# A change to a kernel

A Trainium2 kernel in raw Bass. Each change is traced through the code before it is run; then its result is given, and at the end why.

## The inputs

The reference program's inputs, by name, type and shape:

~~~text
x: float32 [2, 64, 1024]
ctx_4096: float32 [2, 1024, 1024]
L0_xattn_x1_scale: float32 [1]
L0_xattn_x1_zp: float32 [1]
L0_xattn_x2_scale: float32 [1]
L0_xattn_x2_zp: float32 [1]
L0_attn_wq: float32 [1024, 1024]
L0_attn_bq: float32 [1024]
L0_attn_wk: float32 [1024, 256]
L0_attn_bk: float32 [256]
L0_attn_wv: float32 [1024, 256]
L0_attn_bv: float32 [256]
L0_ffn_A: float32 [64, 16, 1024]
L0_ffn_B: float32 [64, 1024, 16]
L0_ffn_Wr: float32 [64, 1024]
L1_xattn_affine_w: float32 [16]
L1_xattn_affine_b: float32 [1]
L1_attn_Wq: float32 [1024, 1024]
L1_attn_Wk: float32 [1024, 256]
L1_attn_Wv: float32 [1024, 256]
L1_attn_Wo: float32 [1024, 1024]
L1_ffn_route_w: float32 [8, 1024]
L1_ffn_A: float32 [8, 16, 1024]
L1_ffn_Bw: float32 [8, 1024, 16]
~~~

## The kernel

This version passes the check below. Parts that the changes do not touch are left out, as marked.

~~~python
from contextlib import ExitStack
import numpy as np
import concourse.bass as bass
from concourse import mybir
F32 = mybir.dt.float32
BF16 = mybir.dt.bfloat16
U32 = mybir.dt.uint32
ALU = mybir.AluOpType
ACT = mybir.ActivationFunctionType
AX = mybir.AxisListType
P = 128
NB = 2
S = 64
D = 1024
KT = D // P
HALF = 512
H, KV, DH = 32, 8, 32
DKV = KV * DH
NPTS = 1024
NN = 16
TILES = NB * NPTS // P
# ... lines 22 to 26 left out
SCALING0 = 2.0
QMAX = 255.0
QMID = 128.0
MAGIC = 12582912.0
# ... lines 31 to 37 stand in the diff
C_ALL = 289
def shape_constants():
    c = np.zeros((P, C_ALL), np.float32)
    c[:, C_ID:C_ID + P] = np.eye(P, dtype=np.float32)
    half = DH // 2
    inv = (1.0 / np.float32(10000.0) ** (np.arange(half, dtype=np.float32) / np.float32(half))).astype(np.float32)
    pos = (np.arange(P) % S).astype(np.float32)
    ang = (pos[:, None] * inv[None, :]).astype(np.float32)
    c[:, C_COS:C_COS + DH] = np.tile(np.cos(ang), (1, 2))
    c[:, C_SIN:C_SIN + DH] = np.concatenate([-np.sin(ang), np.sin(ang)], axis=1)
    c[:, C_MASK:C_MASK + S] = np.where(np.arange(S)[None, :] <= pos[:, None], 0.0, MASKED)
    c[:, C_IOTA:C_IOTA + HI] = np.arange(HI)
    c[:, C_PCOL] = np.arange(P)
    f = np.arange(P) % S
    for b in range(NB):
        for j in range(4):
            c[:, C_SELJ + 4 * b + j] = (np.arange(P) // S == b) & (f % 4 == j)
    c[:, C_SELK:C_SELK + NN] = (f // 4)[:, None] == np.arange(NN)[None, :]
    return c
def build(nc, A, out):
    with ExitStack() as ctx:
        sems = {}
        def sem(name):
            if name not in sems:
                sems[name] = ctx.enter_context(nc.semaphore(name))
            return sems[name]
        def sb(name, shape, dt=F32):
            return ctx.enter_context(nc.sbuf_tensor(name, shape, dt))
        ring = sb("ring", [P, 4 * 2048])
        arc = sb("arc", [P, 8192])
        ard = sb("ard", [P, 8192])
        are = sb("are", [P, 12288])
        x = sb("x", [P, D])
        xn = sb("xn", [P, D])
        xnT = sb("xnT", [P, D])
        bufX = sb("bufX", [P, 2048])
        bufY = sb("bufY", [P, 2048])
        bufZ = sb("bufZ", [P, 1280])
        vsb = sb("vsb", [P, NB, DKV])
        hioh = sb("hioh", [P, TILES * NN, HI], BF16)
        knn_d = sb("knn_d", [P, NPTS])
        knn_rows = sb("knn_rows", [P, 2 * NPTS])
        wrT = sb("wrT", [P, KT, EXPERTS])
# ... lines 81 to 87 stand in the diff
        sden = sb("sden", [P, H])
        v8 = sb("v8", [P, 4, 8])
        idx = sb("idx", [P, TILES, NN], U32)
        lohi = sb("lohi", [P, P], U32)
        lof = sb("lof", [P, P])
        loT = sb("loT", [P, P], BF16)
        rt = sb("rt", [P, 6 * EXPERTS])
        tbl = bufZ[:, 0:192].rearrange("p (t c) -> p t c", t=3)
        tpart = sb("tpart", [P, 3, 64], BF16)
        wsel = sb("wsel", [P, 24])
        veps = sb("veps", [P, 1])
        bperm = sb("bperm", [P, 2 * HALF])
        onesr = bufY[0:1, 1536:1536 + P]
        xout = bufX[:, 0:D]
        ident = cst[:, C_ID:C_ID + P]
        cosb = cst[:, C_COS:C_COS + DH]
        sinb = cst[:, C_SIN:C_SIN + DH]
        maskb = cst[:, C_MASK:C_MASK + S]
# ... lines 106 to 108 left out
        r1, r2, d1, d2, ss = (sc2[:, i:i + 1] for i in range(5))
        dist_ps = ctx.enter_context(nc.psum_tensor("dist_ps", [P, NPTS], F32))
        bank = [dist_ps[:, 0:HALF], dist_ps[:, HALF:NPTS]] + [
            ctx.enter_context(nc.psum_tensor(f"bank{i}", [P, HALF], F32))[:, :] for i in range(2, 8)]
        c2 = arc[:, :].bitcast(BF16).rearrange("p (b k n) -> p b k n", b=NB, k=KT)
        BT = arc[:, :].rearrange("p (c n) -> p c n", c=KT)
        Wo = arc[:, :].rearrange("p (k n) -> p k n", k=KT)
        AT = ard[:, :].rearrange("p (k n) -> p k n", k=KT)
        Wq1 = ard[:, :].rearrange("p (k n) -> p k n", k=KT)
        W0 = are[:, :].rearrange("p (k n) -> p k n", k=KT)
        Wkv1 = are[:, 8192:12288].rearrange("p (k n) -> p k n", k=KT)
# ... lines 120 to 126 left out
        c1T = xnT[:, :].bitcast(BF16).rearrange("p (k b m) -> p k b m", k=KT, b=NB)
        xnTk = xnT[:, :].rearrange("p (k m) -> p k m", k=KT)
# ... lines 129 to 133 left out
        gcopy = [bufZ[:, 256 + HALF * i:256 + HALF * (i + 1)] for i in range(2)]
        masked = [bufX[:, HALF * i:HALF * (i + 1)] for i in range(4)]
# ... lines 136 to 143 left out
        w1T = knn_rows[:, 0:KT * (EXP1 + P)].rearrange("p (k n) -> p k n", k=KT)
        def layer_weights(l):
            if l == 0:
                return (lambda k, h: W0[:, k, h * HALF:(h + 1) * HALF], lambda k: W0[:, k, D:D + DKV],
                        lambda k: W0[:, k, D + DKV:D + 2 * DKV])
            return (lambda k, h: Wq1[:, k, h * HALF:(h + 1) * HALF], lambda k: Wkv1[:, k, 0:DKV],
# ... lines 150 to 157 left out
        def _(sp):
# ... lines 159 to 214 left out
            load(Wo, A["L1_attn_Wo"].rearrange("(k p) n -> p k n", p=P), "ld_wo")
# ... lines 216 to 219 left out
        def _(pe):
            mm, tp = nc.tensor.matmul, nc.tensor.transpose
            def dist(t):
                b, u, n4 = t // 8, (t // 4) % 2, t % 4
                if t == 0:
                    pe.wait_ge(sem("ld_knn"), 8 * 16)
                if t:
                    pe.wait_ge(sem("dist_free"), t)
                q = knn_L[:, b, :].rearrange("r (u i n) -> r u n i", u=2, n=4)[:, u, n4, :]
                for h in range(2):
                    m = mm(bank[h][:, :], q, knn_R[:, b, h * HALF:(h + 1) * HALF], start=True, stop=True)
                m.then_inc(sem("dist_ready"), 1)
            def transpose_x(n):
                for h in range(2):
                    pe.wait_ge(sem("xn_ready"), 2 * NORM_OF[n] + h + 1)
                    for k in range(4 * h, 4 * h + 4):
                        m = tp(bank[2 + h][:, (k % 4) * P:(k % 4 + 1) * P], xn[:, k * P:(k + 1) * P], ident)
                    m.then_inc(sem("xnT_filled"), 1)
            def prep(g, bk):
# ... lines 239 to 243 left out
                for q in range(4):
                    if g < 16:
                        k, c = 2 * j + q // 2, q % 2
                        src = slot[s][:, c * D + k * P:c * D + (k + 1) * P]
                    else:
                        o = (g % 2) * HALF + q * P
                        src = permuted[(g - 16) // 2][:, o:o + P]
                    m = tp(bank[bk][:, q * P:(q + 1) * P], src, ident)
                m.then_inc(sem("prep_filled"), 1)
            def preps(first, n, banks):
                for i in range(n):
                    if i >= len(banks):
                        pe.wait_ge(sem("prep_evac"), first + i - len(banks) + 1)
                    prep(first + i, banks[i % len(banks)])
            def qkv(l, at):
                wq, wk, wv = layer_weights(l)
                groups = [(bank[4], lambda k: wq(k, 0), 0, HALF, "q_filled", "ld_wq"),
                          (bank[5], lambda k: wq(k, 1), HALF, HALF, "q_filled", "ld_wq"),
                          (bank[6][:, 0:DKV], wk, D, DKV, "k_filled", "ld_wk"),
                          (bank[7][:, 0:DKV], wv, D + DKV, DKV, "qkv_done", "ld_wv")]
                for g, (o, w, k0, n, filled, loaded) in enumerate(groups):
                    if l == 0:
                        mm(o, onesr[:, :], bias[:, k0:k0 + n], start=True, stop=False)
                    pe.wait_ge(sem(loaded), 16 * (l + 1))
                    for k in range(KT):
                        if (g, k) in at:
                            dist(at[g, k])
                        m = mm(o, xnTk[:, k, :], w(k), start=(l == 1 and k == 0), stop=(k == KT - 1))
                    m.then_inc(sem(filled), 1)
# ... lines 273 to 278 stand in the diff
                    pe.wait_ge(sem("ld_wr"), 16)
                    for k in range(KT):
                        m = tp(bank[4][:, k * EXPERTS:(k + 1) * EXPERTS], wrraw[:, k * P:(k + 1) * P],
                               ident[0:EXPERTS, 0:EXPERTS])
                    m.then_inc(sem("wrT_filled"), 1)
                    dist(7)
                    preps(*prep_a)
                    pe.wait_ge(sem("prep_evac"), prep_a[0] + prep_a[1])
                pe.wait_ge(sem("rope_done"), 3 * (l + 1))
                for h in range(2):
                    for c in range(4):
                        m = tp(bank[2 + h][:, c * P:(c + 1) * P], bufX[:, (4 * h + c) * P:(4 * h + c + 1) * P], ident)
                    m.then_inc(sem("qT_filled"), 1)
                for a in range(2):
                    m = tp(bank[6][:, a * P:(a + 1) * P], bufX[:, D + a * P:D + (a + 1) * P], ident)
                m.then_inc(sem("kT_filled"), 1)
                pe.wait_ge(sem("qkT_ready"), 3 * (l + 1))
                def scores(r):
                    for a in range(2):
                        for j in range(4):
                            for b in range(NB):
                                m = mm(bank[2 + r][S * b:S * b + S, (4 * a + j) * S:(4 * a + j + 1) * S],
                                       qT[32 * r:32 * r + 32, 4 * a + j, S * b:S * b + S],
                                       kTt[32 * r:32 * r + 32, a, S * b:S * b + S], start=True, stop=True)
                    m.then_inc(sem("scores_filled"), 1)
                def probs_transposed(r):
                    pe.wait_ge(sem("probs_ready"), 4 * l + r + 1)
                    for c in range(4):
                        m = tp(bank[2 + r][:, c * P:(c + 1) * P], bufY[:, r * HALF + c * P:r * HALF + (c + 1) * P], ident)
                    m.then_inc(sem("PT_filled"), 1)
                for r in range(3):
                    scores(r)
                if l == 0:
                    scores(3)
                    dist(8)
                    pe.wait_ge(sem("v_ready"), 4)
                    preps(*prep_b)
                    dist(9)
# ... lines 317 to 322 left out
                for r in range(4):
                    if r < 3:
                        probs_transposed(r + 1)
                    pe.wait_ge(sem("PT_ready"), 4 * l + r + 1)
                    for c in range(4):
                        g = 4 * (c // 2) + r
# ... lines 329 to 345 stand in the diff
                    for h in range(2):
                        m = mm(bank[4 + 2 * b + h][:, :], c1T[:, k, b, :], c2[:, b, k, h * HALF:(h + 1) * HALF],
                               start=(k == 0), stop=(k == KT - 1))
                if i % 4 == 3:
                    m.then_inc(sem("xattn0_filled"), 1)
            dist(2)
            transpose_x(1)
            pe.wait_ge(sem("xnT_ready"), 6)
            pe.wait_ge(sem("ld_bias"), 48)
            attention(0, {(0, 1): 3, (0, 6): 4, (1, 1): 5, (2, 1): 6}, (0, 8, (2, 3)), (8, 8, (6, 7)))
            dist(10)
            preps(16, 8, (2, 3, 4, 5))
            pe.wait_ge(sem("prep_evac"), 24)
            transpose_x(2)
            transpose_low(0)
            pe.wait_ge(sem("xnT_ready"), 8)
            for k in range(KT):
                m = mm(bank[6][:, 0:EXPERTS], xnTk[:, k, :], wrT[:, k, :], start=(k == 0), stop=(k == KT - 1))
            m.then_inc(sem("route_filled"), 1)
            for h in range(2):
                for k in range(KT):
                    if k == 2:
                        dist(11 + h)
                    m = mm(bank[4 + h][:, :], xnTk[:, k, :], AT[:, k, h * HALF:(h + 1) * HALF],
                           start=(k == 0), stop=(k == KT - 1))
# ... lines 371 to 377 stand in the diff
                for c in range(4):
                    m = tp(bank[2 + h][:, c * P:(c + 1) * P], xn[:, (4 * h + c) * P:(4 * h + c + 1) * P], ident)
                m.then_inc(sem("hgT_filled"), 1)
# ... lines 381 to 388 stand in the diff
            pe.wait_ge(sem("lo_ready"), 2)
            tp(bank[0][:, P:2 * P], lof[:, :], ident).then_inc(sem("loT_filled"), 1)
            pe.wait_ge(sem("ld_f1"), 48)
            for h in range(2):
                for k in range(4):
                    m = tp(bank[2 + h][:, k * P:(k + 1) * P], a1raw[:, (4 * h + k) * P:(4 * h + k + 1) * P], ident)
                m.then_inc(sem("f1_filled"), 1)
            for h in range(2):
                pe.wait_ge(sem("perm_ready"), 9)
                for i in range(4):
                    m = tp(bank[4 + h][:, i * P:(i + 1) * P], permuted[8][:, (4 * h + i) * P:(4 * h + i + 1) * P], ident)
# ... lines 400 to 402 left out
            for hi in range(HI):
                m = mm(bank[6][:, 8 * hi:8 * hi + 8], xn[:, hi * LO:(hi + 1) * LO], wsel[:, 16:24], start=True, stop=True)
            m.then_inc(sem("table_filled"), 1)
            for k in range(KT):
                m = tp(bank[7][:, k * EXP1:(k + 1) * EXP1], rwraw[:, k * P:(k + 1) * P], ident[0:EXP1, 0:EXP1])
# ... lines 408 to 410 left out
            for g in range(TILES):
# ... lines 412 to 414 left out
                if g >= 4:
                    pe.wait_ge(sem("gather_copied") if g % 2 else sem("gather_masked"), g // 2 - 1)
                for kk in range(NN):
                    blk = (g % 8) * NN + kk
                    for part in range(3):
# ... lines 420 to 446 stand in the diff
            for k in range(KT):
                m = mm(bank[6][:, 0:EXP1 + P], xnTk[:, k, :], w1T[:, k, :], start=(k == 0), stop=(k == KT - 1))
            m.then_inc(sem("h1_filled"), 1)
            pe.wait_ge(sem("wh_ready"), 1)
            tp(bank[7][:, 0:P], xn[:, 0:P], ident).then_inc(sem("whT_filled"), 1)
            pe.wait_ge(sem("whT_ready"), 1)
            for h in range(2):
                mm(bank[4 + h][:, :], xnTk[:, 0, :], BT1[:, h * HALF:(h + 1) * HALF], start=True, stop=True)\
                    .then_inc(sem("ffn1_filled"), 1)
        @block.scalar
        def _(act):
            cp = nc.scalar.copy
# ... lines 459 to 462 left out
            def permute(u):
# ... lines 464 to 469 left out
                cp(permuted[u].rearrange("p (i k r) -> p i k r", i=8, k=8), src).then_inc(sem("perm_ready"), 1)
            def evac_preps(first, n, banks):
                for i in range(n):
                    g, bk = first + i, banks[i % len(banks)]
                    act.wait_ge(sem("prep_filled"), g + 1)
                    s, j = (g // 4) % 4, g % 4
                    if g < 16:
                        dst = AT[:, 2 * j:2 * j + 2, 256 * s:256 * s + 256]
                        src = bank[bk][:, :].rearrange("p (k n) -> p k n", k=2)
                    else:
                        dst = BT[:, 2 * s + j // 2, (j % 2) * HALF:(j % 2 + 1) * HALF]
                        src = bank[bk][:, :]
                    cp(dst, src).then_inc(sem("prep_evac"), 1)
            def attention(l, prep_a, prep_b):
                if prep_a:
                    act.wait_ge(sem("wrT_filled"), 1)
                    cp(wrT[:, :, :].rearrange("p k e -> p (k e)"), bank[4][:, :]).then_inc(sem("wrT_ready"), 1)
                    evac_preps(*prep_a)
                act.wait_ge(sem("qkv_done"), l + 1)
                for b in range(NB):
                    for dup in range(2):
                        cp(vsb[S * dup:S * dup + S, b, :], bank[7][S * b:S * b + S, 0:DKV]).then_inc(sem("v_ready"), 1)
                for h in range(2):
                    act.wait_ge(sem("qT_filled"), 2 * l + h + 1)
                    cp(bufZ[:, h * HALF:(h + 1) * HALF], bank[2 + h][:, :]).then_inc(sem("qkT_ready"), 1)
                act.wait_ge(sem("kT_filled"), l + 1)
                cp(bufZ[:, D:D + 2 * P], bank[6][:, 0:2 * P]).then_inc(sem("qkT_ready"), 1)
                def exponentials(r):
                    act.wait_ge(sem("scores_shifted"), 4 * l + r + 1)
                    p = bufY[:, r * HALF:(r + 1) * HALF]
                    nc.scalar.activation(p, p, ACT.Exp, scale=ATTN_SCALE).then_inc(sem("probs_ready"), 1)
                def evac_probs(r):
                    act.wait_ge(sem("PT_filled"), 4 * l + r + 1)
                    cp(bufX[:, r * HALF:(r + 1) * HALF], bank[2 + r][:, :]).then_inc(sem("PT_ready"), 1)
                exponentials(0)
                exponentials(1)
                if l == 0:
                    exponentials(2)
                    exponentials(3)
                    evac_preps(*prep_b)
                    for r in range(4):
                        evac_probs(r)
                else:
                    for r in range(2):
                        evac_probs(r)
                        exponentials(2 + r)
                    evac_probs(2)
                    evac_probs(3)
# ... lines 518 to 520 left out
            for i, n in enumerate(("L0_xattn_x1_scale", "L0_xattn_x1_zp", "L0_xattn_x2_scale", "L0_xattn_x2_zp")):
# ... lines 522 to 525 left out
            for n, (o, w) in (("L0_attn_bq", (0, D)), ("L0_attn_bk", (D, DKV)), ("L0_attn_bv", (D + DKV, DKV))):
                load(bufY[0:1, o:o + w], A[n].unsqueeze(0), "ld_bias")
# ... lines 528 to 531 left out
            for h in range(2):
                act.wait_ge(sem("xnT_filled"), h + 1)
                for b in range(NB):
                    src = bank[2 + h][:, :].rearrange("p (k m) -> p k m", k=4)[:, :, S * b:S * b + S]
                    cp(c1T[:, 4 * h:4 * h + 4, b, S * b:S * b + S], src).then_inc(sem("xnT_ready"), 1)
            for i in range(2, 8):
                scale_ctx(i)
            for b in range(NB):
                act.wait_ge(sem("xattn0_filled"), b + 1)
                o, s = S * b, S * (1 - b)
                for h in range(2):
                    nc.scalar.activation(bufX[o:o + S, h * HALF:(h + 1) * HALF], bank[4 + 2 * b + h][s:s + S, :],
                                         ACT.Copy, scale=sc2[s:s + S, 2:3]).then_inc(sem("colsum_ready"), 1)
            act.wait_ge(sem("xattn0_filled"), 2)
            def evac_stage(n):
                for h in range(2):
                    act.wait_ge(sem("xnT_filled"), 2 * n + h + 1)
                    cp(xnT[:, h * HALF:(h + 1) * HALF], bank[2 + h][:, :]).then_inc(sem("xnT_ready"), 1)
            evac_stage(1)
            attention(0, (0, 8, (2, 3)), (8, 8, (6, 7)))
            for u in range(4):
                permute(u)
            evac_preps(16, 8, (2, 3, 4, 5))
            evac_stage(2)
            act.wait_ge(sem("loT_filled"), 1)
            cp(loT[:, :], bank[7][:, P:2 * P]).then_inc(sem("loT_ready"), 1)
            act.wait_ge(sem("route_top"), 1)
            nc.scalar.activation(rt[:, 256:320], rt[:, 0:64], ACT.Exp, bias=rstd[:, 2:3]).then_inc(sem("route_exp"), 1)
            for u in range(4, 8):
                permute(u)
            evac_preps(24, 8, (2, 3))
            for h in range(2):
                act.wait_ge(sem("hgT_filled"), h + 1)
                cp(xnT[:, h * HALF:(h + 1) * HALF], bank[2 + h][:, :]).then_inc(sem("hgT_ready"), 1)
# ... lines 566 to 569 left out
            cp(loT[:, :], bank[0][:, P:2 * P]).then_inc(sem("loT_ready"), 1)
            act.wait_ge(sem("dist_ready"), TILES)
            for h in range(2):
                act.wait_ge(sem("f1_filled"), h + 1)
                cp(w1T[:, 4 * h:4 * h + 4, EXP1:EXP1 + P], bank[2 + h][:, :].rearrange("p (k n) -> p k n", k=4))\
                    .then_inc(sem("f1_evac"), 1)
            act.wait_ge(sem("tile_done"), TILES)
            for h in range(2):
                act.wait_ge(sem("f1_filled"), h + 3)
# ... lines 579 to 585 stand in the diff
                cp(gcopy[p % 2], bank[3 + 2 * (p % 2)][:, :]).then_inc(sem("gather_copied"), 1)
            evac_stage(3)
# ... lines 588 to 594 stand in the diff
        @block.vector
        def _(dve):
            v = nc.vector
            chain = [0]
            def link(ins):
                chain[0] += 1
                ins.then_inc(sem("dve_chain"), 1)
# ... lines 602 to 609 stand in the diff
                for h in range(2):
                    c = slice(h * HALF, (h + 1) * HALF)
                    ins = v.tensor_scalar(xn[:, c], x[:, c], mv[:, 0:1], rstd[:, 0:1], ALU.subtract, ALU.mult)
                    if n:
                        ins.then_inc(sem("xn_ready"), 1)
                return ins
# ... lines 616 to 635 left out
            def high_parts(b):
                ib = idx[:, 8 * b:8 * b + 8, :].rearrange("p t k -> p (t k)")
                link(v.tensor_scalar(lohi[:, :], ib, 7, None, ALU.logical_shift_right))
                link(v.tensor_tensor(hioh[:, P * b:P * b + P, :], lohi[:, :].unsqueeze(2).to_broadcast([P, P, HI]),
                                     iota8.unsqueeze(1).to_broadcast([P, P, HI]), ALU.is_equal))
            def onehot(q):
                b, c = q // 4, q % 4
                dve.wait_ge(sem("lo_bcast"), q + 1)
                a = LOb[b][:, 4096 * c:4096 * c + 4096]
                v.tensor_scalar(a, a, pcol, None, ALU.is_equal).then_inc(sem("onehot_ready"), 1)
            def round_ctx(i):
                dve.wait_ge(sem("ctx_scaled"), i + 1)
                v.tensor_scalar(slot[i % 4], slot[i % 4], QMAX, MAGIC, ALU.min, ALU.add).then_inc(sem("ctx_rounded"), 1)
            def rope(src, lo, g):
                hd, nr = DH // 2, src.shape[1] // (g * DH)
                ps = src.rearrange("p (r j d) -> p r j d", j=g, d=DH)
                flat, prod = bufX[:, lo:lo + nr * g * DH], bufZ[:, lo:lo + nr * g * DH]
                dst = flat.rearrange("p (j r d) -> p r j d", j=g, d=DH)
                a = prod.rearrange("p (j r d) -> p r j d", j=g, d=DH)
                def table(t, w):
                    return t.unsqueeze(1).unsqueeze(1).to_broadcast([P, nr, g, w])
                v.tensor_tensor(a, ps, table(cosb, DH), ALU.mult)
                v.tensor_tensor(dst[:, :, :, 0:hd], ps[:, :, :, hd:DH], table(sinb[:, 0:hd], hd), ALU.mult)
                link(v.tensor_tensor(dst[:, :, :, hd:DH], ps[:, :, :, 0:hd], table(sinb[:, hd:DH], hd), ALU.mult))
                v.tensor_tensor(flat, flat, prod, ALU.add).then_inc(sem("rope_done"), 1)
            def attention(l, mid, late):
                for h in range(2):
                    dve.wait_ge(sem("q_filled"), 2 * l + h + 1)
                    rope(bank[4 + h], h * HALF, 4)
                    for t in mid[h]:
                        neighbours(t)
                dve.wait_ge(sem("k_filled"), l + 1)
                rope(bank[6][:, 0:DKV], D, 1)
                for t in mid[2]:
                    neighbours(t)
                smv = smx[:, :].rearrange("p (a r j) -> p r a j", a=2, r=4)
                sdv = sden[:, :].rearrange("p (a r j) -> p r a j", a=2, r=4)
                for r in range(4):
                    dve.wait_ge(sem("scores_filled"), 4 * l + r + 1)
                    ps = bank[2 + r][:, :].rearrange("p (c m) -> p c m", c=8)
                    pd = bufY[:, r * HALF:(r + 1) * HALF].rearrange("p (c m) -> p c m", c=8)
                    mx = rt[:, 8 * r:8 * r + 8]
                    if l:
                        link(v.tensor_tensor(pd, ps, maskb.unsqueeze(1).to_broadcast([P, 8, S]), ALU.add))
                        ps = pd
                    link(v.tensor_reduce(mx, ps, AX.X, ALU.max))
                    v.tensor_tensor(pd, ps, mx.unsqueeze(2).to_broadcast([P, 8, S]), ALU.subtract)\
                        .then_inc(sem("scores_shifted"), 1)
                if late:
                    neighbours(late[0])
                    low_parts(0)
                    high_parts(0)
                for r in range(4):
                    dve.wait_ge(sem("probs_ready"), 4 * l + r + 1)
                    ins = v.tensor_reduce(sdv[:, r], bufY[:, r * HALF:(r + 1) * HALF].rearrange("p (a j m) -> p a j m", a=2, j=4),
                                          AX.X, ALU.add)
                link(ins)
# ... lines 693 to 708 stand in the diff
            link(v.tensor_scalar(pts[:, 2, :], left[:, 2, :], -0.5, None, ALU.mult))
            link(v.tensor_copy(ptp[:, 0], pts[:, :, :]))
            link(v.tensor_tensor(left[:, :, :], pts[:, :, :], ptp[:, 0], ALU.subtract))
            link(v.tensor_copy(ptp[:, 1], left[:, :, :]))
# ... lines 713 to 716 left out
            def quantiser():
                dve.wait_ge(sem("ld_scal"), 64)
                v.reciprocal(sc2[:, 0:1], s1).then_inc(sem("scal_ready"), 1)
                v.reciprocal(sc2[:, 1:2], s2).then_inc(sem("scal_ready"), 1)
                v.tensor_scalar(sc2[:, 2:3], z1, -1.0, QMID, ALU.mult, ALU.add).then_inc(sem("scal_ready"), 1)
                v.tensor_scalar(sc2[:, 3:4], z2, -1.0, QMID, ALU.mult, ALU.add).then_inc(sem("scal_ready"), 1)
                v.tensor_tensor(sc2[:, 4:5], s1, s2, ALU.mult).then_inc(sem("scal_ready"), 1)
                dve.wait_ge(sem("scal_ready"), 5)
            dve.wait_ge(sem("ld_x"), 16)
            statistics(0)
            link(statistics(1))
            link(normalise(0, quantiser))
            link(v.tensor_scalar(xn[:, :], xn[:, :], r1, z1, ALU.mult, ALU.add))
# ... lines 730 to 740 stand in the diff
            link(v.tensor_tensor(wsel[:, 0:16], cst[:, C_SELK:C_SELK + NN], scal[:, 4:20], ALU.mult))
# ... lines 742 to 750 stand in the diff
                for h in range(2):
                    dve.wait_ge(sem("colsum_ready"), 2 * b + h + 1)
                    ins = v.scalar_tensor_tensor(out=bufX[o:o + S, D + h * HALF:D + (h + 1) * HALF],
                                                 in0=bank[4 + 2 * b + h][o:o + S, :], scalar=sc2[o:o + S, 7:8],
                                                 in1=bufX[o:o + S, h * HALF:(h + 1) * HALF], op0=ALU.add, op1=ALU.add)
                    if b:
                        link(ins)
                        xs = x[:, h * HALF:(h + 1) * HALF]
                        link(v.scalar_tensor_tensor(out=xs, in0=bufX[:, D + h * HALF:D + (h + 1) * HALF], scalar=ss,
                                                    in1=xs, op0=ALU.mult, op1=ALU.add))
                        ins = statistics(h)
            link(ins)
# ... lines 763 to 773 stand in the diff
            link(v.tensor_copy(s, bank[6][:, 0:EXPERTS]))
            link(v.max(v8[:, 2, :], s))
            link(v.match_replace(s1_, v8[:, 2, :], s, LOWEST))
            v.tensor_scalar(rstd[:, 2:3], v8[:, 2, 0:1], -1.0, None, ALU.mult).then_inc(sem("route_top"), 1)
# ... lines 778 to 782 left out
            link(v.tensor_tensor(G, ex, sel, ALU.mult))
            link(v.tensor_reduce(sc2[:, 9:10], G, AX.X, ALU.add))
            link(v.reciprocal(sc2[:, 10:11], sc2[:, 9:10]))
            link(v.tensor_scalar(sc2[:, 11:12], sc2[:, 10:11], SCALING0, None, ALU.mult))
            for h in range(2):
# ... lines 788 to 790 left out
                v.tensor_tensor(xn[:, h * HALF:(h + 1) * HALF].rearrange("p (e r) -> p e r", r=RANK),
                                bank[4 + h][:, :].rearrange("p (e r) -> p e r", r=RANK),
                                G[:, 32 * h:32 * h + 32].unsqueeze(2).to_broadcast([P, 32, RANK]), ALU.mult)\
# ... lines 794 to 798 left out
            for h in range(2):
                dve.wait_ge(sem("ffn0_filled"), h + 1)
                xv = x[:, :].rearrange("p (q i) -> p i q", i=8)[:, 4 * h:4 * h + 4, :]
                ins = v.scalar_tensor_tensor(out=xv, in0=bank[6 + h][:, :].rearrange("p (i q) -> p i q", i=4),
                                             scalar=sc2[:, 11:12], in1=xv, op0=ALU.mult, op1=ALU.add)
                link(ins)
                ins = statistics(h, xv)
                if h == 0:
                    onehot(0)
# ... lines 808 to 813 stand in the diff
            link(v.tensor_copy(tpart[:, 0, :], tbl[:, 0, :]))
            link(v.tensor_tensor(tbl[:, 1, :], tbl[:, 0, :], tpart[:, 0, :], ALU.subtract))
# ... lines 816 to 843 stand in the diff
                xs = x[:, h * HALF:(h + 1) * HALF]
                ins = v.scalar_tensor_tensor(out=xs, in0=bank[h][:, :], scalar=scal[:, 20:21], in1=xs, op0=ALU.add, op1=ALU.add)
                link(ins)
# ... lines 847 to 857 stand in the diff
            dve.wait_ge(sem("h1_filled"), 1)
            lg = rt[:, 0:8]
            link(v.tensor_copy(lg, bank[6][:, 0:EXP1]))
            link(v.max(v8[:, 2, :], lg))
            link(v.max_index(idx[:, 0, 0:8], v8[:, 2, :], lg))
            link(v.tensor_copy(rt[:, 8:9], idx[:, 0, 0:1]))
            link(v.tensor_scalar(rt[:, 16:24], iota8, rt[:, 8:9], v8[:, 2, 0:1], ALU.is_equal, ALU.mult))
            dve.wait_ge(sem("xnT_ready"), 12)
            v.tensor_tensor(xn[:, 0:P].rearrange("p (e r) -> p e r", r=RANK),
                            bank[6][:, EXP1:EXP1 + P].rearrange("p (e r) -> p e r", r=RANK),
                            rt[:, 16:24].unsqueeze(2).to_broadcast([P, EXP1, RANK]), ALU.mult).then_inc(sem("wh_ready"), 1)
            xo = xout.rearrange("p (q i) -> p i q", i=8)
            for h in range(2):
                dve.wait_ge(sem("ffn1_filled"), h + 1)
                xv = x[:, :].rearrange("p (q i) -> p i q", i=8)[:, 4 * h:4 * h + 4, :]
                v.tensor_tensor(xo[:, 4 * h:4 * h + 4, :], bank[4 + h][:, :].rearrange("p (i q) -> p i q", i=4), xv, ALU.add)\
                    .then_inc(sem("out_ready"), 1)
        @block.gpsimd
        def _(pool):
# ... lines 877 to 882 left out
            def power(n):
                pool.wait_ge(sem("stats_ready"), n + 1)
                g.tensor_scalar(veps[:, :], mv[:, 1:2], EPS, None, ALU.add).then_inc(sem("veps_ready"), 1)
                pool.wait_ge(sem("veps_ready"), n + 1)
                g.tensor_tensor(rstd[:, 0:1], veps[:, :], rstd[:, 1:2], ALU.pow).then_inc(sem("rstd_ready"), 1)
            def broadcast_low(q):
                b, c = q // 4, q % 4
                pool.wait_ge(sem(f"row_done{b}"), 16)
                a = LOb[b][:, 4096 * c:4096 * c + 4096]
                g.partition_broadcast(a, a[0:1, :], P).then_inc(sem("lo_bcast"), 1)
            power(0)
            for i in range(8):
                pool.wait_ge(sem("ctx_rounded"), i + 1)
                b, kp = i // 4, i % 4
                g.tensor_scalar(c2[:, b, 2 * kp:2 * kp + 2, :].rearrange("p k n -> p (k n)"), slot[i % 4], 1.0,
                                -(MAGIC + QMID), ALU.mult, ALU.add).then_inc(sem("c2_ready"), 1)
            power(1)
            power(2)
# ... lines 901 to 907 stand in the diff
                    pool.wait_ge(sem("gather_done"), 2 * p - 2)
                g.tensor_tensor(masked[2 + p % 2].rearrange("p (k j h) -> p k j h", k=NN, j=4),
# ... lines 910 to 917 stand in the diff
        "L0_attn_wq", "L0_attn_bq", "L0_attn_wk", "L0_attn_bk", "L0_attn_wv", "L0_attn_bv",
        "L0_ffn_A", "L0_ffn_B", "L0_ffn_Wr", "L1_xattn_affine_w", "L1_xattn_affine_b",
        "L1_attn_Wq", "L1_attn_Wk", "L1_attn_Wv", "L1_attn_Wo", "L1_ffn_route_w", "L1_ffn_A", "L1_ffn_Bw"]
def kernel(**inputs):
# ... lines 922 to 929 left out
    out = nc.dram_tensor("out", (NB, S, D), F32, kind="ExternalOutput").ap()
# ... lines 931 to 933 left out
~~~

## The check

Each version is built for the chip and then run in the instruction-level simulator with its race detector on. The run must end, and the outputs must be finite and agree with the reference within bounds. A version can fail by a data race, a semaphore race, a deadlock, NaN or inf, wrong values, a read of memory that it has not written, or a refusal by the build. The simulator fills memory that was never written with NaN and refuses most reads of bytes that still belong to an earlier tile. The race detector takes semaphore waits and drains, with what follows from them, as order. Queue order serves between TensorE's matmuls and transposes, except in the row-tile case below; on another engine it does not order a compute instruction's write after an earlier compute instruction's read, whatever the distance. It also counts as data races, when nothing orders them, two engines on one PSUM bank and 32-partition quadrant, reads included; two matmuls from different row tiles of one tiling mode into one bank and quadrant; and two Pool instructions in which different Q7 cores both read or both write the same 16 partitions, the cores being counted from each operand's start partition. A wait on an engine's compute instruction covers its earlier compute instructions. Most reads of SBUF or PSUM bytes last written under another tensor's name are refused, padding included.

## Change 1, to the kernel above

~~~diff
--- before.py
+++ after.py
@@ -31,7 +31,7 @@
 EPS = 1e-5
 ATTN_SCALE = float(1.0 / np.sqrt(np.float32(DH)))
 LOWEST = -3.0e38
-ONEHOT_AT = {1: 2, 2: 3, 3: 4, 4: 5, 5: 6, 6: 7}
+ONEHOT_AT = {0: 3, 2: 4, 3: 5, 4: 6, 5: 7}
 MASKED = -1.0e30
 NORM_OF = (0, 1, 2, 4, 5)
 C_ID, C_COS, C_SIN, C_MASK, C_IOTA, C_PCOL, C_SELJ, C_SELK = 0, 128, 160, 192, 256, 264, 265, 273
@@ -81,7 +81,7 @@
         cst = sb("cst", [P, C_ALL])
         scal = sb("scal", [P, 24])
         sc2 = sb("sc2", [P, 16])
-        stats = sb("stats", [P, 2, 6])
+        stats = sb("stats", [P, 4, 6])
         mv = sb("mv", [P, 2])
         rstd = sb("rstd", [P, 3])
         smx = sb("smx", [P, H])
@@ -273,6 +273,12 @@
             def transpose_low(b):
                 pe.wait_ge(sem("lo_ready"), b + 1)
                 tp(bank[7][:, P:2 * P], lof[:, :], ident).then_inc(sem("loT_filled"), 1)
+            def transpose_heads(n):
+                pe.wait_ge(sem("heads_ready"), n + 1)
+                for i in range(4):
+                    c = 4 * (i // 2) + 2 * n + i % 2
+                    m = tp(bank[2 + n][:, i * P:(i + 1) * P], xn[:, c * P:(c + 1) * P], ident)
+                m.then_inc(sem("oT_filled"), 1)
             def attention(l, at, prep_a, prep_b):
                 qkv(l, at)
                 if prep_a:
@@ -329,17 +335,20 @@
                         o = (2 * g + c % 2) * DH
                         for dup in range(2):
                             for b in range(NB):
-                                m = mm(bank[6 + dup][S * b:S * b + S, o:o + DH],
+                                m = mm(bank[6 - 2 * (r // 2) + dup][S * b:S * b + S, o:o + DH],
                                        PT[S * dup:S * dup + S, r, c, S * b:S * b + S],
                                        vsb[S * dup:S * dup + S, b, g * DH:(g + 1) * DH], start=True, stop=True)
-                m.then_inc(sem("attn_filled"), 1)
+                    if r % 2:
+                        m.then_inc(sem("attn_filled"), 1)
+                    if l and r == 2:
+                        transpose_heads(0)
             pe.wait_ge(sem("ld_cst"), 16)
             dist(0)
             transpose_x(0)
             pe.wait_ge(sem("xnT_ready"), 4)
             for i in range(8):
                 b = i // 4
-                if i == 4:
+                if i == 2:
                     dist(1)
                 pe.wait_ge(sem("c2_ready"), i + 1)
                 for k in range(2 * (i % 4), 2 * (i % 4) + 2):
@@ -371,7 +380,6 @@
                 m.then_inc(sem("h0_filled"), 1)
             dist(13)
             preps(24, 8, (2, 3))
-            dist(14)
             pe.wait_ge(sem("prep_evac"), 32)
             pe.wait_ge(sem("hg_ready"), 2)
             for h in range(2):
@@ -381,8 +389,8 @@
             pe.wait_ge(sem("hgT_ready"), 2)
             for h in range(2):
                 for c in range(KT):
-                    if h == 0 and c == 3:
-                        dist(15)
+                    if h == 0 and c in (0, 7):
+                        dist(14 if c == 0 else 15)
                     m = mm(bank[6 + h][:, :], xnTk[:, c, :], BT[:, c, h * HALF:(h + 1) * HALF],
                            start=(c == 0), stop=(c == KT - 1))
                 m.then_inc(sem("ffn0_filled"), 1)
@@ -420,27 +428,24 @@
                         m = mm(bank[2 + g % 4][:, kk * 32:(kk + 1) * 32], LOb[b][:, blk * P:(blk + 1) * P],
                                tpart[:, part, 32 * b:32 * b + 32], start=(part == 0), stop=(part == 2))
                 m.then_inc(sem("gather_filled"), 1)
-            pe.wait_ge(sem("gather_done"), TILES)
             R = bufY[:, 0:D].rearrange("p (u j m) -> p u j m", u=2, j=4)
-            for j in range(4):
-                for u in range(2):
+            for u in range(2):
+                pe.wait_ge(sem("gather_done"), TILES if u else TILES - 3)
+                for j in range(4):
                     m = tp(bank[j // 2][:, (j % 2) * 256 + u * P:(j % 2) * 256 + (u + 1) * P], R[:, u, j, :], ident)
-                if j % 2:
-                    m.then_inc(sem("mixed_filled"), 1)
+                    if u and j % 2:
+                        m.then_inc(sem("mixed_filled"), 1)
             transpose_x(3)
             pe.wait_ge(sem("xnT_ready"), 10)
             attention(1, {}, None, None)
-            pe.wait_ge(sem("heads_ready"), 1)
-            for h in range(2):
-                for c in range(4):
-                    m = tp(bank[2 + h][:, c * P:(c + 1) * P], xn[:, (4 * h + c) * P:(4 * h + c + 1) * P], ident)
-                m.then_inc(sem("oT_filled"), 1)
+            transpose_heads(1)
             pe.wait_ge(sem("ld_wo"), 16)
-            pe.wait_ge(sem("oT_ready"), 2)
-            for h in range(2):
-                for c in range(KT):
-                    m = mm(bank[4 + h][:, :], xnTk[:, c, :], Wo[:, c, h * HALF:(h + 1) * HALF],
-                           start=(c == 0), stop=(c == KT - 1))
+            for h in range(2):
+                for i, c in enumerate((0, 1, 4, 5, 2, 3, 6, 7)):
+                    if h == 0 and i % 4 == 0:
+                        pe.wait_ge(sem("oT_ready"), i // 4 + 1)
+                    m = mm(bank[6 + h][:, :], xnTk[:, c, :], Wo[:, c, h * HALF:(h + 1) * HALF],
+                           start=(i == 0), stop=(i == KT - 1))
                 m.then_inc(sem("wo_filled"), 1)
             transpose_x(4)
             pe.wait_ge(sem("xnT_ready"), 12)
@@ -579,7 +584,7 @@
                 cp(BT1[:, h * HALF:(h + 1) * HALF], bank[4 + h][:, :]).then_inc(sem("f1_evac"), 1)
             act.wait_ge(sem("f1_filled"), 5)
             cp(w1T[:, :, 0:EXP1], bank[7][:, 0:KT * EXP1].rearrange("p (k n) -> p k n", k=KT)).then_inc(sem("f1_evac"), 1)
-            for p in range(TILES // 2):
+            for p in range(TILES // 2 - 1):
                 act.wait_ge(sem("gather_filled"), 2 * p + 2)
                 if p >= 2:
                     act.wait_ge(sem("pool_masked"), p - 1)
@@ -588,7 +593,8 @@
             attention(1, None, None)
             for h in range(2):
                 act.wait_ge(sem("oT_filled"), h + 1)
-                cp(xnT[:, h * HALF:(h + 1) * HALF], bank[2 + h][:, :]).then_inc(sem("oT_ready"), 1)
+                cp(xnT[:, :].rearrange("p (a n m) -> p n a m", a=2, n=2)[:, h],
+                   bank[2 + h][:, :].rearrange("p (a m) -> p a m", a=2)).then_inc(sem("oT_ready"), 1)
             evac_stage(4)
             act.wait_ge(sem("whT_filled"), 1)
             cp(xnTk[:, 0, :], bank[7][:, 0:P]).then_inc(sem("whT_ready"), 1)
@@ -602,8 +608,8 @@
                 dve.wait_ge(sem("dve_chain"), chain[0])
             def statistics(h, view=None):
                 return v.bn_stats(stats[:, h, :], x[:, h * HALF:(h + 1) * HALF] if view is None else view)
-            def normalise(n, meanwhile=None):
-                v.bn_aggr(mv[:, :], stats[:, :, :]).then_inc(sem("stats_ready"), 1)
+            def normalise(n, meanwhile=None, parts=2):
+                v.bn_aggr(mv[:, :], stats[:, 0:parts, :]).then_inc(sem("stats_ready"), 1)
                 if meanwhile:
                     meanwhile()
                 dve.wait_ge(sem("rstd_ready"), n + 1)
@@ -693,16 +699,25 @@
                 link(v.reciprocal(smx[:, :], sden[:, :]))
                 for t in late[1:]:
                     neighbours(t)
-                dve.wait_ge(sem("attn_filled"), l + 1)
-                rd = smx[:, :].rearrange("p (g u) -> p g u", u=2)
-                ov = xn[:, :].rearrange("p (g u d) -> p g u d", g=16, u=2)
-                for u in range(2):
-                    ins = v.tensor_tensor(ov[:, :, u, :], bank[6 + u][:, :].rearrange("p (g d) -> p g d", g=16),
-                                          rd[:, :, u].unsqueeze(2).to_broadcast([P, 16, DH]), ALU.mult)
-                return ins
-            def add_to_x(first, last=False):
-                ins = v.tensor_tensor(x[:, :], x[:, :], first, ALU.add)
-                link(ins)
+                for n in range(2):
+                    dve.wait_ge(sem("attn_filled"), 2 * l + n + 1)
+                    rd = smx[:, :].rearrange("p (a n g u) -> p n a g u", a=2, n=2, g=4)[:, n]
+                    ov = xn[:, :].rearrange("p (a n g u d) -> p n a g u d", a=2, n=2, g=4, u=2)[:, n]
+                    for u in range(2):
+                        b = bank[6 - 2 * n + u].rearrange("p (a n g d) -> p n a g d", a=2, n=2, g=4)[:, n]
+                        for a in range(2):
+                            ins = v.tensor_tensor(ov[:, a, :, u, :], b[:, a], rd[:, a, :, u].unsqueeze(2).to_broadcast([P, 4, DH]),
+                                                  ALU.mult)
+                    if l:
+                        ins.then_inc(sem("heads_ready"), 1)
+                    else:
+                        link(ins)
+                        xs, xh = (t[:, :].rearrange("p (a n m) -> p n a m", a=2, n=2)[:, n] for t in (x, xn))
+                        link(v.tensor_tensor(xs, xs, xh, ALU.add))
+                        for a in range(2):
+                            ins = v.bn_stats(stats[:, 2 * n + a, :], xs[:, a])
+                if l == 0:
+                    link(ins)
             dve.wait_ge(sem("ld_xy"), 32)
             link(v.tensor_tensor(left[:, 0:2, :], pts[:, 0:2, :], pts[:, 0:2, :], ALU.mult))
             link(v.tensor_tensor(left[:, 2, :], left[:, 0, :], left[:, 1, :], ALU.add))
@@ -730,11 +745,17 @@
             link(v.tensor_scalar(xn[:, :], xn[:, :], 0.0, QMAX, ALU.max, ALU.min))
             v.tensor_scalar(xn[:, :], xn[:, :], MAGIC, MAGIC + QMID, ALU.add, ALU.subtract).then_inc(sem("xn_ready"), 2)
             dve.wait_ge(sem("xn_ready"), 2)
+            def sums():
+                link(v.tensor_reduce(sc2[:, 5:6], xn[:, :], AX.X, ALU.add))
+                link(v.scalar_tensor_tensor(out=sc2[:, 6:7], in0=d1, scalar=float(D), in1=sc2[:, 5:6], op0=ALU.mult, op1=ALU.add))
+                link(v.tensor_tensor(sc2[:, 7:8], sc2[:, 6:7], d2, ALU.mult))
             between = {2: (nearest, 0), 3: (next_nearest, 0), 4: (nearest, 1), 5: (next_nearest, 1)}
             for i in range(8):
                 if i in between:
                     step, t = between[i]
                     step(t)
+                if i == 6:
+                    sums()
                 round_ctx(i)
             dve.wait_ge(sem("ld_cst"), 16)
             dve.wait_ge(sem("ld_affine"), 32)
@@ -742,9 +763,6 @@
             link(v.tensor_reduce(sc2[:, 8:9], wsel[:, 0:16], AX.X, ALU.add))
             v.tensor_scalar(wsel[:, 16:24], cst[:, C_SELJ:C_SELJ + 8], sc2[:, 8:9], None, ALU.mult)\
                 .then_inc(sem("wsel_ready"), 1)
-            link(v.tensor_reduce(sc2[:, 5:6], xn[:, :], AX.X, ALU.add))
-            link(v.scalar_tensor_tensor(out=sc2[:, 6:7], in0=d1, scalar=float(D), in1=sc2[:, 5:6], op0=ALU.mult, op1=ALU.add))
-            link(v.tensor_tensor(sc2[:, 7:8], sc2[:, 6:7], d2, ALU.mult))
             for b in range(NB):
                 dve.wait_ge(sem("xattn0_filled"), b + 1)
                 o = S * b
@@ -763,11 +781,8 @@
             normalise(1)
             for t in (2, 3, 4):
                 neighbours(t)
-            link(attention(0, [[5], [6], [7]], [8, 9]))
-            add_to_x(xn[:, :])
-            statistics(0)
-            link(statistics(1))
-            normalise(2)
+            attention(0, [[5], [6], [7]], [8, 9])
+            normalise(2, parts=4)
             neighbours(10)
             s, s1_, s2_, sel, ex, G = (rt[:, 64 * i:64 * i + 64] for i in range(6))
             dve.wait_ge(sem("route_filled"), 1)
@@ -808,6 +823,8 @@
                     high_parts(1)
             link(ins)
             normalise(3)
+            onehot(1)
+            onehot(2)
             dve.wait_ge(sem("table_filled"), 1)
             link(v.tensor_copy(tbl[:, 0, :].rearrange("p (m h) -> p m h", m=8),
                                bank[6][:, 0:64].rearrange("p (h m) -> p m h", m=8)))
@@ -816,28 +833,29 @@
             link(v.tensor_copy(tpart[:, 1, :], tbl[:, 1, :]))
             link(v.tensor_tensor(tbl[:, 2, :], tbl[:, 1, :], tpart[:, 1, :], ALU.subtract))
             v.tensor_copy(tpart[:, 2, :], tbl[:, 2, :]).then_inc(sem("table_ready"), 1)
-            onehot(1)
             R = bufY[:, 0:D].rearrange("p (u j b m) -> p u b j m", u=2, j=4, b=NB)
             def fold(g):
                 b, u, n4 = g // 8, (g // 4) % 2, g % 4
                 v.tensor_reduce(R[:, u, b, :, n4 * NN:(n4 + 1) * NN].rearrange("p j k -> p k j"),
                                 masked[2 * (g % 2) + g // 2 % 2].rearrange("p (k j h) -> p k j h", k=NN, j=4),
                                 AX.X, ALU.add).then_inc(sem("gather_done"), 1)
-            for p in range(TILES // 2):
-                g = 2 * p
-                if p in ONEHOT_AT:
-                    onehot(ONEHOT_AT[p])
+            def mask(g, to):
                 dve.wait_ge(sem("gather_filled"), g + 1)
-                v.tensor_tensor(masked[p % 2].rearrange("p (k j h) -> p k j h", k=NN, j=4),
+                v.tensor_tensor(masked[to].rearrange("p (k j h) -> p k j h", k=NN, j=4),
                                 bank[2 + g % 4][:, :].rearrange("p (k j h) -> p k j h", k=NN, j=4),
                                 hioh[:, g * NN:(g + 1) * NN, :].unsqueeze(2).to_broadcast([P, NN, 4, HI]), ALU.mult)\
                     .then_inc(sem("gather_masked"), 1)
+            for p in range(TILES // 2):
+                if p in ONEHOT_AT:
+                    onehot(ONEHOT_AT[p])
+                mask(2 * p, p % 2)
                 if p:
                     dve.wait_ge(sem("pool_masked"), p)
-                    fold(g - 1)
+                    fold(2 * p - 1)
                 dve.wait_ge(sem("gather_masked"), p + 1)
-                fold(g)
-            dve.wait_ge(sem("pool_masked"), TILES // 2)
+                fold(2 * p)
+            mask(TILES - 1, 3)
+            dve.wait_ge(sem("gather_masked"), TILES // 2 + 1)
             fold(TILES - 1)
             for h in range(2):
                 dve.wait_ge(sem("mixed_filled"), h + 1)
@@ -847,11 +865,11 @@
                 ins = statistics(h)
             link(ins)
             normalise(4)
-            attention(1, [[], [], []], []).then_inc(sem("heads_ready"), 1)
+            attention(1, [[], [], []], [])
             for h in range(2):
                 dve.wait_ge(sem("wo_filled"), h + 1)
                 xs = x[:, h * HALF:(h + 1) * HALF]
-                link(v.tensor_tensor(xs, bank[4 + h][:, :], xs, ALU.add))
+                link(v.tensor_tensor(xs, bank[6 + h][:, :], xs, ALU.add))
                 ins = statistics(h)
             link(ins)
             normalise(5)
@@ -901,7 +919,9 @@
             for q in range(4):
                 broadcast_low(q)
             power(3)
-            for p in range(TILES // 2):
+            broadcast_low(4)
+            broadcast_low(5)
+            for p in range(TILES // 2 - 1):
                 gr = 2 * p + 1
                 pool.wait_ge(sem("gather_copied"), p + 1)
                 if p >= 2:
@@ -910,8 +930,8 @@
                                 gcopy[p % 2].rearrange("p (k j h) -> p k j h", k=NN, j=4),
                                 hioh[:, gr * NN:(gr + 1) * NN, :].unsqueeze(2).to_broadcast([P, NN, 4, HI]), ALU.mult)\
                     .then_inc(sem("pool_masked"), 1)
-                if p < 4:
-                    broadcast_low(4 + p)
+                if p < 2:
+                    broadcast_low(6 + p)
             power(4)
             power(5)
 _INS = ["x", "ctx_4096", "L0_xattn_x1_scale", "L0_xattn_x1_zp", "L0_xattn_x2_scale", "L0_xattn_x2_zp",
~~~

### Trace

1. Hunks in diff order.
 - `ONEHOT_AT` is remapped; one-hots 1 and 2 move ahead of the table.
 - `stats` grows to [P,4,6], 48 bytes more per partition.
 - `transpose_heads(n)` is added: it reads `xn`, writes banks 2 and 3, and uses `heads_ready` and `oT_filled`.
 - The PV matmul output moves from `bank[6 + dup]` to `bank[6 - 2 * (r // 2) + dup]`; `attn_filled` now rises after r=1 and r=3.
 - `dist(1)`, `dist(14)` and `dist(15)` move.
 - The R transposes are split by u and wait on `gather_done` 13 and 16.
 - The Wo product goes to banks 6 and 7 with a new k order.
 - ACT runs 7 gather copies and evacuates oT into a permuted `xnT` view.
 - DVE: `normalise` gains `parts`, head scaling comes in two halves, `sums()` moves, and `mask` also handles tile 15.
 - Pool runs 7 pairs and broadcasts chunks 4 and 5 earlier.

2. One-hot and broadcast counts. Pool issues broadcasts 0..3, `power(3)`, 4, 5, then 6 and 7 at p=0 and p=1. DVE `onehot(q)` waits `lo_bcast` >= q+1. The q order is 0,1,2, then 3 at p=0, 4 at p=2, 5 at p=3, 6 at p=4, 7 at p=5, so each appears once. Chunks 6 and 7 need `gather_copied` 1 and 2, which tiles 0..3 of batch 0 feed, and DVE asks for them at p=4 and p=5. No cycle shows. What shares bytes with `LOb[1]` is in omitted lines, so the earlier overwrite by broadcasts 4 and 5 cannot be fully judged.

3. Statistics in four parts. In `(a n m)` with a=2, n=2, m is 256. `xs[:, a]` is therefore columns 512a+256n to +256, and the four calls cover 0..1023 once with equal counts. The last `bn_stats` is linked before `normalise(2, parts=4)`, and that wait covers the earlier DVE instructions. The older `bn_aggr` read of `stats` is ordered by `stats_ready` through `rstd_ready`. Every later call reads parts 0 and 1, which `statistics` writes. Closed.

4. Head indexing. For r and c, o/32 = 8(c//2) + 2r + c%2. With n = r//2 this is 8a + 4n + (2(r%2) + c%2), which matches `(a n g d)` with g=4. Softmax column 16a+4r+j equals 16a+8n+2g+u, which matches the `rd` view. Values are consistent if the banks hold what they should.

5. Banks of the PV product. Banks 4 and 5 are new targets there, so who else holds them? Score output is `bank[2 + r]`, hence bank 5 for r=3. Then `probs_transposed(r)` writes `bank[2 + r][:, c * P:(c + 1) * P]` for c=0..3, the entire bank: r=0 bank 2, r=1 bank 3, r=2 bank 4, r=3 bank 5. ACT empties it with `cp(bufX[:, r * HALF:(r + 1) * HALF], bank[2 + r][:, :]).then_inc(sem("PT_ready"), 1)`.

6. The PE loop by hand, l=0.
 - r=0: `probs_transposed(1)` fills bank 3, then wait `PT_ready` >= 1; PV writes banks 6 and 7.
 - r=1: `probs_transposed(2)` fills bank 4, then wait `PT_ready` >= 2; PV writes banks 6 and 7, and `attn_filled` becomes 1.
 - r=2: `probs_transposed(3)` fills bank 5 and raises `PT_filled` to 4. Then wait `PT_ready` >= 3. The index is 6 - 2*1 + dup, so dup=0 writes bank 4 and dup=1 writes bank 5.
 - r=3: wait `PT_ready` >= 4, and PV again writes banks 4 and 5.

7. Is bank 4 safe at r=2? `PT_ready` 3 is the end of `evac_probs(2)`, the reader of bank 4. Yes, bank 4 is free.

8. Is bank 5 safe at r=2? Its reader is `evac_probs(3)`, which gives `PT_ready` 4. ACT runs evacuations 0,1,2,3 in order, so value 3 says nothing about the fourth. PE meets no other wait between `PT_ready` >= 3 and the dup=1 matmuls. ACT starts the fourth copy once `PT_filled` is 4, and PE can be writing bank 5 on partitions 0-127 (S*b, b=0,1) at that moment. The omitted lines before the loop come ahead of `probs_transposed(3)`, so they cannot supply this order.

9. Does the overlap cover the same bytes? For r=2, c=0, dup=1, g=2 and o=128, so columns 128..159 of bank 5 are written. The copy reads 0..511. Both byte overlap and bank and quadrant conflict hold. The Trainium skill's PSUM page says TensorE writing while ScalarE reads one bank and quadrant raises a collision, and that such accesses need a semaphore. Queue order between the transpose and the PV matmuls protects nothing for ACT. If the matmul lands first, ACT copies PV numbers as probabilities, so the missing order also matters for values.

10. Layer 1 repeats it: wait `PT_ready` >= 7 at r=2, while the reader of bank 5 gives 8. The race exists in both layers, and layer 0 comes first.

11. Before that point, could anything fail earlier? `dist(1)` at i=2 waits `dist_free` 1. DVE reaches nearest(0) and next_nearest(0) at i=2 and i=3, with `dist(0)` already issued, so no cycle is visible. `sums()` reads `xn` after `xn_ready` and uses d1 and d2 after `scal_ready` 5; its links order the columns of `sc2`.

12. Later places. `mask(15, 3)` reads bank 5 after `gather_filled` 16. Its write to `masked[3]` follows fold(11), which the wait on `gather_masked` 8 at p=7 covers because mask(14) was issued after fold(11). `gather_done` 13 means folds 0..12, which contain all u=0 tiles (0-3, 8-11). PE's largest `gather_copied` wait is 6, and ACT gives 7. The Wo k order 0,1,4,5,2,3,6,7 matches the two oT halves: transpose n holds chunks 4(i//2)+2n+i%2, and the ACT view places them there. `transpose_heads(0)` uses bank 2, emptied long before. These close.

13. Weighing. The certain fault is the unordered pair on bank 5 between PE's r=2, dup=1 matmuls and ACT's `evac_probs(3)`. No printed wait lies between them, and it occurs first in layer 0's attention. Wrong values could follow, but the race detector should report the pair. The unseen sharing of `LOb[1]` is only a lesser doubt. The forecast is a data race.

Verdict before the run: it fails with a data race (chance of passing: 4 in 100).

### Result

The version failed with a data race.

~~~text
PsumBankConflict: PSUM bank conflict (core 0): Activation READ(bank5) and the earlier PE WRITE(bank5) both use PSUM bank 5, partitions 0-31, and nothing orders them: the earlier instruction is PE instruction #309 and engine Activation is only synchronized with PE instructions through #298.
Prior Instruction I-493 :  PE Matmult out=[dt.float32@bank5_set+384:[[512, 64], [1, 32]]] in=[dt.float32@vsb_set+32960:[[512, 64], [1, 32]], dt.float32@bufX_set+132352:[[2048, 64], [1, 64]]] start_tensor_calc=True stop_tensor_calc=True tile_size=(64, 64) tile_position=(64, 0) 
Current Instruction I-1901 : ACT TensorCopy wait:S[PT_filled]>=4 out=[dt.float32@bufX_set+1536:[[2048, 128], [1, 512]]] in=[dt.float32@bank5_set:[[512, 128], [1, 512]]]  update:S[PT_ready]++1
~~~

## Trying a fix

Step 8 found it: PE instruction #309 is the r=2, dup=1 matmul into bank 5, Activation's TensorCopy at `PT_filled` 4 is `evac_probs(3)`. Wait for its `PT_ready` increment. Likewise, `preps(16, ...)` may overwrite banks 4 and 5 during DVE's new reads; keep it on 2 and 3.

~~~diff
--- before.py
+++ after.py
@@ -330,5 +330,5 @@
                     if r < 3:
                         probs_transposed(r + 1)
-                    pe.wait_ge(sem("PT_ready"), 4 * l + r + 1)
+                    pe.wait_ge(sem("PT_ready"), 4 * l + (r + 1 if r < 2 else 4))
                     for c in range(4):
                         g = 4 * (c // 2) + r
@@ -364,5 +364,5 @@
             attention(0, {(0, 1): 3, (0, 6): 4, (1, 1): 5, (2, 1): 6}, (0, 8, (2, 3)), (8, 8, (6, 7)))
             dist(10)
-            preps(16, 8, (2, 3, 4, 5))
+            preps(16, 8, (2, 3))
             pe.wait_ge(sem("prep_evac"), 24)
             transpose_x(2)
@@ -557,5 +557,5 @@
             for u in range(4):
                 permute(u)
-            evac_preps(16, 8, (2, 3, 4, 5))
+            evac_preps(16, 8, (2, 3))
             evac_stage(2)
             act.wait_ge(sem("loT_filled"), 1)
~~~

At r=2 PE has already issued `probs_transposed(3)`, so waiting for the fourth evacuation cannot deadlock, and it frees bank 5 in both layers. Preps 16 to 23 alternate over banks 2 and 3 with matching `prep_evac` waits, as preps 24 to 31 do; banks 4 and 5 are next written after `xnT_ready` 8, behind DVE's reads. No space is added. Left-out lines, chiefly the sharing of `LOb[1]`, remain the main risk. Chance of passing: 83 in 100.

The patched version passed the check.

The run confirms that waiting for the fourth evacuation at r=2 closes the reported conflict; the patched version was not run on a chip. It is a cure. It gives up overlap of the r=2, dup=0 matmuls, which need only bank 4, with that evacuation. The two prep hunks also give up alternation over four banks; they guard against a possible conflict that depends on prep's left-out waits, and no run tested them alone.

## Why change 1 failed

The rule is from the Trainium skill's PSUM page: a TensorE write and a ScalarE read of one bank and quadrant need an order. Before the change, every PV product went to banks 6 and 7, which the probability transposes of the loop never use, so a wait for the current evacuation was enough.

On a chip that page reports a collision error and wrong data for such readers, and a matmul landing first would replace probabilities.

The trace in hindsight. The forecast of a data race was right, and step 8 decided it; steps 6 and 9 hold. Step 9 works out c=0, while the matmul in the message, at column 384 of bank 5, is the c=2 one of the same trip. Step 2 left the sharing of `LOb[1]` open on omitted lines. The patched version passes with those broadcasts untouched, which speaks for them.

The trace missed a likely second conflict: `preps(16, 8, (2, 3, 4, 5))` writes banks 4 and 5, while DVE may still read the r=2 and r=3 heads there. `dist(10)` appears to wait only for neighbour work placed before those reads, though prep's own waits are left out. The patched version moves those preps to banks 2 and 3. No run reported this conflict, so it remains unconfirmed.

To carry over. When a matmul output moves to a PSUM bank used by a software-pipelined loop, compare the semaphore value waited for with the value given by the reader of that bank's newest contents, including the transpose issued one trip ahead. Then check who next writes the bank before the new output is read.
